# A change to a kernel

A Trainium2 kernel in raw Bass. Each change is traced through the code before it is run; then its result is given, and at the end why.

## The inputs

The reference program's inputs, by name, type and shape:

~~~text
x: float32 [3125, 128]
src: int32 [103125]
dst: int32 [103125]
edge_attr_32: float32 [103125, 32]
edge_weight: float32 [103125]
L0_gnn_W: float32 [32, 128]
L0_gnn_b: float32 [32]
L0_gnn_att_src: float32 [4, 32]
L0_gnn_att_dst: float32 [4, 32]
L2_gnn_w_in: float32 [128, 64]
L2_gnn_b_in: float32 [64]
L2_gnn_w_f1: float32 [32, 64]
L2_gnn_b_f1: float32 [64]
L2_gnn_w_f2: float32 [64, 64]
L2_gnn_b_f2: float32 [64]
L2_gnn_w_o1: float32 [64, 128]
L2_gnn_b_o1: float32 [128]
L2_gnn_w_o2: float32 [128, 128]
L2_gnn_b_o2: float32 [128]
L3_gnn_WQ: float32 [128, 128]
L3_gnn_bQ: float32 [128]
L3_gnn_WK: float32 [128, 128]
L3_gnn_bK: float32 [128]
L3_gnn_WV: float32 [128, 128]
L3_gnn_bV: float32 [128]
L3_gnn_WO: float32 [128, 128]
L3_gnn_bO: float32 [128]
L3_gnn_W1: float32 [128, 128]
L3_gnn_b1: float32 [128]
L3_gnn_W2: float32 [128, 128]
L3_gnn_b2: float32 [128]
L3_gnn_ln1_g: float32 [128]
L3_gnn_ln1_b: float32 [128]
L3_gnn_ln2_g: float32 [128]
L3_gnn_ln2_b: float32 [128]
~~~

## The kernel

This version passes the check below. Parts that the changes do not touch are left out, as marked.

~~~python
from contextlib import ExitStack
import math
import concourse.bass as bass
from concourse import mybir
F32 = mybir.dt.float32
BF16 = mybir.dt.bfloat16
F16 = mybir.dt.float16
I16 = mybir.dt.int16
I32 = mybir.dt.int32
U32 = mybir.dt.uint32
ALU = mybir.AluOpType
ACT = mybir.ActivationFunctionType
RMAX = bass.bass_isa.ReduceOp.max
RADD = bass.bass_isa.ReduceOp.add
AXX = mybir.AxisListType.X
SP_ENGINE = mybir.EngineType.SP
PE_ENGINE = mybir.EngineType.PE
P = 128
N = 3125
D = 128
E = 103125
NCH = 7
CH = 448
NP = NCH * CH
HALF = NP // 2
NB = 112
NBLK = NP // NB
BPC = CH // NB
TILES = -(-E // P)
LASTE = E - (TILES - 1) * P
G = 13
BODY = 2 * G
ITERS = TILES // BODY
IB = -(-TILES // P)
H0 = 4
O0 = 32
R = 32
F2 = 64
NH = 8
HD = D // NH
# ... lines 41 to 48 stand in the diff
WIN = 64
BPSUM = 512
FAR = 10000.0
CREDIT = BODY
assert TILES == ITERS * BODY
STEPS = [
# ... lines 55 to 58 left out
def ln_steps(n):
    return [f"{n}_mean", f"{n}_center", f"{n}_square", f"{n}_var", f"{n}_std", f"{n}_recip", f"{n}_out"]
def table_steps(n):
    return [f"{n}_{s}{q}" for q in range(NBLK // NCH) for s in ("mm", "cp")]
STEPS += ln_steps("ln0") + ["whT_mm", "whT_cp"] + table_steps("ta") + table_steps("tw")
STEPS += ["passA", "cnt_cp", "logit_pad", "logit_leaky", "logit_max", "logit_all", "logit_neg", "logit_exp",
# ... lines 65 to 71 stand in the diff
STEPS += ln_steps("ln4") + ["g1", "w1_mm", "w1_relu", "w2_mm", "w2_add"] + ln_steps("ln5") + ["g2", "x4"]
STEPS += [f"fin_{s}{q}" for q in range(NBLK // NCH) for s in ("mm", "cp")]
AT = {name: n + 1 for n, name in enumerate(STEPS)}
def build(nc, t, out):
    ctx = ExitStack()
    with ctx:
        def sb(name, shape, dt):
            return ctx.enter_context(nc.sbuf_tensor(name, shape, dt))
        def sem(name):
            return ctx.enter_context(nc.semaphore(name))
        tab_a = nc.dram_tensor("tab_a", (NP, 2 * H0), F32).ap()
        tab_w = nc.dram_tensor("tab_w", (NP, O0 + H0), F32).ap()
        tab_h = nc.dram_tensor("tab_h", (NP, D), F32).ap()
        tab_2 = nc.dram_tensor("tab_2", (NP, F2), F32).ap()
# ... lines 86 to 91 stand in the diff
            return ap.rearrange("p (c n) -> p c n", c=NCH)
        xT = sb("xT", [P, NP], F32)
        hT = sb("hT", [P, NP], F32)
        va = sb("va", [P, NP], F32)
        vb = sb("vb", [P, NP], F32)
        cnt = sb("cnt", [P, NP], F32)
        tabs = sb("tabs", [NB, NBLK, D], F32)
        EC = IB * P
        ew = sb("ew", [P, EC], F32)
        dst_key = sb("dst_key", [P, TILES], F16)
        src_key = sb("src_key", [P, TILES], F16)
        dst_idx = sb("dst_idx", [P, TILES], I16)
        src_idx = sb("src_idx", [P, TILES], I16)
        padneg = sb("padneg", [P, 1], F32)
        ed = sb("ed", [P, TILES * H0], F32)
        e4 = ed[:, :]
        ga = sb("ga", [P, 2, G, 2 * D], F32)
        gb = sb("gb", [P, 2, G, D], F32)
        msg = sb("msg", [P, G * D], F32)
        res = sb("res", [P, G * D], F32)
        parts = sb("parts", [P, 2, 3, G * D], BF16)
# ... lines 113 to 119 left out
            .rearrange("p (t s) -> p t s", s=3 * H0)
        lk = gb[:, :, :, :].rearrange("p a k f -> p (a k f)")[:, 0:TILES * H0]
        key_a = sb("key_a", [P, EC], BF16)
        key_b = sb("key_b", [P, EC], BF16)
# ... lines 124 to 130 stand in the diff
        onehot = sb("onehot", [P, 2, NP], BF16)
        alpha = sb("alpha", [P, G * H0], F32)
# ... lines 133 to 145 stand in the diff
        def small_bf():
            return small[:, :].bitcast(BF16)
        iota_i = vb[:, :].bitcast(I32)
        iota_h = sb("iota_h", [P, NP], F16)
        ident = sb("ident", [P, P], F32)
        avg = sb("avg", [P, P], F32)
        ones_bf = sb("ones_bf", [P, P], BF16)
        ident_bf = sb("ident_bf", [P, P], BF16)
        ones_row = sb("ones_row", [1, P], F32)
# ... lines 155 to 158 left out
        colred = sb("colred", [P, 4], F32)
# ... lines 160 to 168 left out
        w_f1 = sb("w_f1", [R, F2], F32)
        w_f2 = sb("w_f2", [F2, F2], F32)
# ... lines 171 to 175 left out
        ROW = {}
# ... lines 177 to 184 left out
        def col(name):
            n = COLS.index(name)
            k = t[name].shape[0]
            return cols[0:k, n:n + 1]
        node_step = sem("node_step")
# ... lines 190 to 202 left out
        attr_used = sem("attr_used")
        flt_T = sem("flt_T")
        flt_Tc = sem("flt_Tc")
        flt_h = sem("flt_h")
        flt_abs = sem("flt_abs")
        flt_exp = sem("flt_exp")
        flt_ln = sem("flt_ln")
# ... lines 210 to 215 stand in the diff
        def e4h_at(tile):
            return heads(ed[:, bass.ds(tile * H0, G * H0)])
        def exp_group(b):
            return parts[:, b, 0, 0:G * 3 * H0].rearrange("p (k h) -> p k h", k=G)
# ... lines 220 to 226 stand in the diff
        def parts_wide(b):
            return [parts[:, b, s, :].rearrange("p (k f) -> p k f", f=D) for s in range(3)]
        def parts_narrow(b):
# ... lines 230 to 244 stand in the diff
                    self.rest1 = sem(f"rest1_{q}")
                    self.part2 = sem(f"part2_{q}")
                if scores:
                    self.score = [sem(f"score{n}_{q}") for n in range(scores)]
                    self.weight = sem(f"weight_{q}")
                if local:
                    self.rows_in = [sem(f"rows_in0_{q}"), sem(f"rows_in1_{q}")]
                    self.rows_used = sem(f"rows_used_{q}")
                    self.turned = sem(f"turned_{q}")
                    self.turned_sb = sem(f"turned_sb_{q}")
                    self.local = sem(f"local_{q}")
            def have_rows(self, i):
                return (i + 1) * (16 * G * self.gathers)
        pA = Pass("A", 1, parts=False, local=True)
# ... lines 259 to 265 stand in the diff
        FULL = N // NB
        REST = N - FULL * NB
        LASTQ = NBLK // NCH - 1
        def begin(eng, name):
            if AT[name] > 1:
                eng.wait_ge(node_step, AT[name] - 1)
# ... lines 272 to 274 left out
        loads = [(tabs[:, 0:FULL, :], xv[0:FULL * NB, :].rearrange("(b p) f -> p b f", p=NB)),
# ... lines 276 to 287 left out
        def _(sp):
# ... lines 289 to 309 left out
            def store(table, width, stage, c0=0):
                sp.wait_ge(node_step, AT[stage])
                sp.dma_start(dram_tab(table)[:, :, c0:c0 + width], tabs[:, :, 0:width]).then_inc(tab_done, 16)
            def window_rows(q, table, c0, width, into):
                with sp.Fori(0, ITERS) as i:
                    for b in range(2):
                        sp.wait_ge(q.rows_used, i * 2 + (b + 1))
                        _, offs = nc.values_load_multi_w_load_instructions(
                            win_off[0:1, bass.ds((i * BODY + b * G) * 2, 2 * G)], engines=[SP_ENGINE],
                            min_val=0, max_val=NCH * BPSUM - WIN,
                            skip_runtime_bounds_check_because="windows() keeps them in the tile's chunk")
                        for k in range(G):
                            for w in range(2):
                                off = offs[2 * k + w]
                                row = nc.s_assert_within(
                                    off - (off // BPSUM) * (BPSUM - CH), 0, NP - WIN,
                                    skip_runtime_bounds_check_because="windows() keeps them among the nodes")
                                sp.dma_start(win_rows[w * WIN:(w + 1) * WIN, b, k, into:into + width],
                                             table[bass.ds(row, WIN), c0:c0 + width]).then_inc(q.rows_in[b], 16)
            store(tab_a, 2 * H0, f"ta_cp{LASTQ}")
            sp.wait_ge(cov_ready, 1)
            sp.wait_ge(tab_done, 16)
            with sp.If(sp.value_load(covered[0:1, 0:1], min_val=0, max_val=1)):
                window_rows(pA, tab_a, H0, H0, 0)
# ... lines 334 to 340 stand in the diff
                    sp.dma_start(gb[:, b, :, 0:R], av[bass.ds(first, G * P), :].rearrange("(k e) f -> e k f", e=P))\
                        .then_inc(attr_in[b], 16)
                else:
                    sp.dma_start(gb[:, b, 0:G - 1, 0:R],
# ... lines 345 to 350 left out
            with sp.Fori(1, ITERS - 1) as i:
                for b in range(2):
                    sp.wait_ge(attr_used, i * 2 + (b - 1))
                    attributes(b, i * (BODY * P) + b * G * P, P)
# ... lines 355 to 360 stand in the diff
            sp.wait_ge(node_step, AT[f"fin_cp{LASTQ}"])
            sp.dma_start(out[0:FULL * NB, :].rearrange("(b p) f -> p b f", p=NB), tabs[:, 0:FULL, :])\
                .then_inc(out_done, 16)
            sp.dma_start(out[FULL * NB:N, :], tabs[0:REST, FULL, :]).then_inc(out_done, 16)
            sp.wait_ge(out_done, 32)
        @block.gpsimd
        def _(pool):
            count = [0]
            def link(ins):
                count[0] += 1
                ins.then_inc(const_step, 1)
                pool.wait_ge(const_step, count[0])
            link(nc.gpsimd.memset(ident[:, :], 0.0))
            link(nc.gpsimd.affine_select(out=ident[:, :], in_=ident[:, :], compare_op=ALU.not_equal, fill=1.0,
                                         base=0, pattern=[[-1, P]], channel_multiplier=1))
            link(nc.gpsimd.memset(sel[:, :], 0.0))
            for m in range(3):
                link(nc.gpsimd.affine_select(out=sel[:, :], in_=sel[:, :], compare_op=ALU.not_equal, fill=1.0,
                                             base=-H0 * m, pattern=[[-1, H0]], channel_multiplier=1))
            link(nc.gpsimd.memset(headm[:, :], 1.0))
            link(nc.gpsimd.affine_select(out=headm[:, :], in_=headm[:, :], compare_op=ALU.is_ge, fill=0.0,
                                         base=0, pattern=[[-HD, NH]], channel_multiplier=1))
# ... lines 383 to 385 left out
            def gather(q, tables):
                pool.sem_inc(q.taken, 2)
                with pool.Fori(0, ITERS) as i:
                    for b in range(2):
                        pool.wait_ge(q.taken, i * 2 + (b + 1))
                        pool.nop(nofuse=True)
                        for table, idx, staged, buf, width in tables:
                            nc.gpsimd.tensor_copy(staged[:, b, :], idx[:, bass.ds(i * BODY + b * G, G)])\
                                .then_inc(q.idx_staged, 1)
                        pool.wait_ge(q.idx_staged, (i * 2 + (b + 1)) * len(tables))
                        pool.nop(nofuse=True)
                        for k in range(G):
                            for table, idx, staged, buf, width in tables:
                                nc.gpsimd.indirect_dma_start(
                                    buf[:, b, k, 0:width], None, table[:, :],
                                    bass.IndirectOffsetOnAxis(ap=staged[:, b, k:k + 1].bitcast(U32), axis=0))\
                                    .then_inc(q.gathered[b], 16)
            begin(pool, "win_flag")
            nc.gpsimd.partition_all_reduce(colred[:, 1:2], colred[:, 0:1], P, RMAX).then_inc(node_step, 1)
            by_src, by_dst = (src_idx, idx_a), (dst_idx, idx_b)
            pool.wait_ge(tab_done, 16)
            pool.wait_ge(node_step, AT["keys"])
# ... lines 408 to 412 left out
            begin(pool, "logit_all")
            nc.gpsimd.partition_all_reduce(colred[:, 1:2], colred[:, 0:1], P, RMAX).then_inc(node_step, 1)
            pool.wait_ge(tab_done, 32)
            gather(pC, [(tab_w, *by_src, ga, O0 + H0)])
# ... lines 417 to 423 stand in the diff
            nc.gpsimd.partition_all_reduce(zall[:, :], zsum[:, :], P, RADD).then_inc(node_step, 1)
        @block.scalar
        def _(act):
            def stage(name, *args, **kw):
                begin(act, name)
                nc.scalar.activation(*args, **kw).then_inc(node_step, 1)
# ... lines 430 to 432 left out
            def table(n, width, done):
                for r in range(LASTQ + 1):
# ... lines 435 to 437 left out
                    nc.scalar.activation(tabs[:, r * NCH:(r + 1) * NCH, 0:width], acc[0:NB, :, 0:width], ACT.Copy)\
                        .then_inc(node_step, 1)
            def turn_copy(q, i, b, s):
                k0, k1 = (0, WB) if s == 0 else (WB, G)
# ... lines 442 to 445 left out
            def split(q, i, b, source, widths):
                g1 = i * 2 + (b + 1)
                first, second = widths(b)[0:2]
                act.wait_ge(q.msg, g1)
                act.wait_ge(q.oh_used, i * BODY + (b * G + CREDIT - G))
                nc.scalar.activation(first, source(b), ACT.Copy).then_inc(q.part1, 1)
                act.wait_ge(q.rest1, g1)
                nc.scalar.activation(second, res_of(source(b)), ACT.Copy).then_inc(q.part2, 1)
# ... lines 454 to 469 left out
            with act.Fori(0, ITERS) as i:
                for b in range(2):
                    act.wait_ge(pB.oh_used, i * BODY + (b * G + CREDIT - G))
                    act.nop(nofuse=True)
                    nc.scalar.activation(exp_group(b), exp_parts[:, bass.ds(i * BODY + b * G, G), :], ACT.Copy)\
                        .then_inc(pB.part3, 1)
# ... lines 476 to 483 left out
            with act.Fori(0, ITERS) as i:
                for b in range(2):
                    act.wait_ge(pD.gathered[b], pD.have_rows(i))
                    act.wait_ge(pD.oh_used, i * BODY + (b * G + CREDIT - G))
                    nc.scalar.activation(parts_wide(b)[0], ga[:, b, :, 0:D], ACT.Copy).then_inc(pD.part1, 1)
                    act.wait_ge(pD.rest1, i * 2 + (b + 1))
# ... lines 490 to 514 stand in the diff
            stage("o1_abs", nodes(vb[:, :]), acc[:, :, 0:CH], ACT.Abs, bias=b_o1)
            stage("o1_exp", vb[:, :], vb[:, :], ACT.Exp, scale=-1.0)
            stage("o1_ln", vb[:, :], vb[:, :], ACT.Ln, bias=1.0)
            layernorm("ln3")
            table("tq", D, 4)
# ... lines 520 to 522 left out
            with act.Fori(0, ITERS) as i:
                for b in range(2):
                    g1 = i * 2 + (b + 1)
                    act.wait_ge(pF_all.score[3], g1)
                    nc.scalar.activation(ex[:, :, :], sc[:, :, :], ACT.Exp).then_inc(pF_all.weight, 1)
# ... lines 528 to 533 left out
        def _(dve):
            def step(ins):
                ins.then_inc(node_step, 1)
            def split(q, i, b, source, widths, credit=0):
                g1 = i * 2 + (b + 1)
                first, second, third = widths(b)
                dve.wait_ge(q.part1, g1)
                nc.vector.tensor_tensor(res_of(source(b)), source(b), first, ALU.subtract).then_inc(q.rest1, 1)
                dve.wait_ge(q.part2, g1)
                nc.vector.tensor_tensor(third, res_of(source(b)), second, ALU.subtract).then_inc(q.part3, 1)
                dve.wait_ge(q.part3, g1)
# ... lines 545 to 547 left out
            def onehot_tile(q, i, n, key):
                dve.wait_ge(q.oh_used, i * BODY + (n - 1 + CREDIT))
                nc.vector.tensor_scalar(onehot[:, n % 2, :], iota_h[:, :], key[:, bass.ds(i * BODY + n, 1)], None,
                                        ALU.is_equal).then_inc(q.oh_ready, 1)
# ... lines 552 to 577 left out
                def link(ins):
                    n[0] += 1
                    ins.then_inc(win_step, 1)
                    dve.wait_ge(win_step, n[0])
# ... lines 582 to 726 left out
            def edges_D(targets):
                with dve.Fori(0, ITERS) as i:
                    for b in range(2):
                        g1 = i * 2 + (b + 1)
                        first, second, third = parts_wide(b)
                        dve.wait_ge(pD.part1, g1)
                        nc.vector.tensor_tensor(res_of(msg_wide(b)), ga[:, b, :, 0:D], first, ALU.subtract)\
                            .then_inc(pD.rest1, 1)
                        dve.wait_ge(pD.part2, g1)
                        dve.sem_inc(pD.taken, 1)
                        nc.vector.tensor_tensor(third, res_of(msg_wide(b)), second, ALU.subtract).then_inc(pD.part3, 1)
                        dve.wait_ge(pD.part3, g1)
# ... lines 739 to 742 left out
            begin(dve, "mean_recip")
            step(nc.vector.reciprocal(cnt[:, :], cnt[:, :]))
            begin(dve, "mean_mul")
            step(nc.vector.tensor_tensor(nodes(va[:, :]), nodes(cnt[:, :]), acc[:, :, 0:CH], ALU.mult))
# ... lines 747 to 790 stand in the diff
            begin(dve, "x3")
            step(nc.vector.scalar_tensor_tensor(out=nodes(xT[:, :]), in0=acc[:, :, 0:CH], scalar=col("L2_gnn_b_o2"),
                                                in1=nodes(xT[:, :]), op0=ALU.add, op1=ALU.add))
            layernorm("ln3", xT[:, :], True)
            begin(dve, "passF")
            def edges_F(targets):
                with dve.Fori(0, ITERS) as i:
                    for b in range(2):
                        g1 = i * 2 + (b + 1)
                        dve.wait_ge(pF_all.gathered[b], pF_all.have_rows(i))
                        nc.vector.tensor_tensor(msg[:, :].rearrange("p (k f) -> p k f", f=D), gb[:, b, :, :],
                                                ga[:, b, :, 0:D], ALU.mult).then_inc(pF_all.score[0], 1)
                        dve.wait_ge(pF_all.score[0], g1)
# ... lines 804 to 806 left out
                        dve.wait_ge(pF_all.score[1], g1)
                        nc.vector.tensor_scalar(sc[:, :, :], sc[:, :, :], 1.0 / math.sqrt(HD), 5.0, ALU.mult, ALU.min)\
                            .then_inc(pF_all.score[2], 1)
                        dve.wait_ge(pF_all.score[2], g1)
# ... lines 811 to 853 left out
        def _(pe):
# ... lines 855 to 877 left out
            def open_acc(rows_out):
                for c in range(NCH):
                    mm(acc[0:rows_out, c, 0:CH], zero_bf[:, 0:rows_out], zero_bf[:, :], start=True, stop=False)
# ... lines 881 to 884 left out
            def scatter_tile(q, stationaries, i, b, k):
                n = b * G + k
                pe.wait_ge(q.oh_ready, i * BODY + (n + 1))
                for st in stationaries(b, k):
                    for c in range(NCH):
                        ins = mm(acc[0:st.shape[1], c, 0:CH], st, onehot[:, n % 2, c * CH:(c + 1) * CH],
                                 start=False, stop=False)
                ins.then_inc(q.oh_used, 1)
            def all_nodes(q, stationaries):
                with pe.Fori(0, ITERS) as i:
                    for b in range(2):
                        if stationaries is not counting:
                            pe.wait_ge(q.part3, i * 2 + (b + 1))
                        for k in range(G):
                            scatter_tile(q, stationaries, i, b, k)
# ... lines 900 to 965 left out
            def narrow(b, k):
                return [parts[:, b, 0, k * D:(k + 1) * D], parts[:, b, 1, k * F2:(k + 1) * F2]]
# ... lines 968 to 973 left out
            for name, staged in (("dst_T", stage_f), ("ka_T", va), ("kb_T", vb), ("src_T", stage_f), ("w_T", stage_f)):
                begin(pe, name)
                if staged is not stage_f:
                    staged = staged[:, 0:EC].rearrange("p (b e) -> p b e", e=P)
                for j in range(IB):
                    ins = nc.tensor.transpose(acc[:, j, 0:P], staged[:, j, :], ident[:, :])
                ins.then_inc(node_step, 1)
            begin(pe, "wT_T")
            nc.tensor.transpose(small[0:O0, 0:2 * H0], att[:, :], ident[0:2 * H0, 0:2 * H0])
            nc.tensor.transpose(small[:, 64:64 + O0], w0[:, :], ident[0:O0, 0:O0]).then_inc(node_step, 1)
# ... lines 984 to 990 left out
            for blk in range(NBLK):
                ins = mm(small[0:NB, blk * H0:(blk + 1) * H0], va[0:3 * H0, blk * NB:(blk + 1) * NB], sel[:, :],
                         start=True, stop=True)
            ins.then_inc(node_step, 1)
            scatter("passC", wide, P, pC, pC, lambda: in_windows(pC, wide))
            layernorm("ln1", xT)
            table("th", hT, None)
# ... lines 998 to 1046 stand in the diff
            layernorm("ln3", xT)
            for n, name in ((0, "tq"), (1, "tk"), (2, "tv")):
                table(name, hT, wsq[:, n, :], ROW["L3_gnn_b" + "QKV"[n]])
            scatter("passF", wide, P, pF_all, pF_all, lambda: in_windows(pF_all, wide))
            dense("wo_mm", wsq[:, 3, :], va)
# ... lines 1052 to 1076 left out
~~~

## The check

Each version is built for the chip and then run in the instruction-level simulator with its race detector on. The run must end, and the outputs must be finite and agree with the reference within bounds. A version can fail by a data race, a semaphore race, a deadlock, NaN or inf, wrong values, a read of memory that it has not written, or a refusal by the build. The simulator fills memory that was never written with NaN and refuses most reads of bytes that still belong to an earlier tile.

## Change 1, to the kernel above

~~~diff
--- before.py
+++ after.py
@@ -41,8 +41,8 @@
 SUB = 4
 SUBS = [(k, min(SUB, G - k)) for k in range(0, G, SUB)]
 NSUB = len(SUBS)
-AHEAD = 3
-assert NSUB * AHEAD < G
+ROWM = F2 + 1
+GE = G * P
 EPS = 1e-5
 LOG2 = float(math.log(2.0))
 BIG = 1e30
@@ -65,7 +65,7 @@
           "exp_b1", "exp_r1", "exp_b2", "exp_b3"]
 STEPS += ["passB", "den_cp", "den_mm", "den_eps", "den_recip", "passC", "x1"]
 STEPS += ln_steps("ln1") + table_steps("th") + ["passD", "mean_max", "mean_recip", "mean_mul", "x2"]
-STEPS += ln_steps("ln2") + table_steps("t2") + ["passE", "agg_cp", "o1_mm"]
+STEPS += ln_steps("ln2") + table_steps("t2") + ["before", "counts", "counts_mm", "places", "filters", "passE", "agg_cp", "o1_mm"]
 STEPS += ["o1_relu", "o1_abs", "o1_exp", "o1_ln", "o1_sum", "o2_mm", "x3"]
 STEPS += ln_steps("ln3") + table_steps("tq") + table_steps("tk") + table_steps("tv") + ["passF"]
 STEPS += ["z_sum", "z_all", "z_recip", "z_head", "z_red", "att_cp", "wo_mm", "wo_add"]
@@ -86,6 +86,7 @@
         tab_q = nc.dram_tensor("tab_q", (NP, D), F32).ap()
         win_d = nc.dram_tensor("win_d", (IB * P, 2), I16).ap()
         tab_kv = nc.dram_tensor("tab_kv", (NP, 2 * D), F32).ap()
+        tab_m = nc.dram_tensor("tab_m", (TILES * P, ROWM), F32).ap()
         acc = ctx.enter_context(nc.psum_tensor("acc", [P, NCH, 512], F32))
         small = ctx.enter_context(nc.psum_tensor("small", [P, 512], F32))
         def nodes(ap):
@@ -124,7 +125,7 @@
         win_off = sb("win_off", [1, 2 * TILES], I16)
         covered = sb("covered", [1, 1], I32)
         iota_w = sb("iota_w", [P, WIN], BF16)
-        wtmp = sb("wtmp", [P, 16, IB], F32)
+        wtmp = sb("wtmp", [P, 8, IB], F32)
         win_st = sb("win_st", [P, IB, 2], I16)
         idx_a = sb("idx_a", [P, 2, G], I32)
         idx_b = sb("idx_b", [P, 2, G], I32)
@@ -133,13 +134,33 @@
         ex = sb("ex", [P, G, NH], F32)
         exv = sb("exv", [P, G, NH], F32)
         zacc = sb("zacc", [P, G, NH], F32)
-        attrT, hid, hid_r, hid_e = (vb[0:rows_, n * SUB * P:(n + 1) * SUB * P]
+        attrT, hid, hid_r, hid_e = ([v[0:rows_, n * SUB * P:(n + 1) * SUB * P] for v in (va, vb)]
                                     for n, rows_ in enumerate((R, F2, F2, F2)))
+        mrows = cnt[:, 0:2 * G * ROWM].rearrange("p (a k f) -> p a k f", a=2, f=ROWM)
+        before = cnt[:, 2 * G * ROWM:2 * G * ROWM + P]
+        place_i = ed[:, 0:TILES].bitcast(I32)
+        place_f = ed[:, TILES:2 * TILES]
+        halves = ed[:, 2 * TILES:4 * TILES].bitcast(F16)
+        blk_of, rank, mask, sums = (halves[:, n * TILES:(n + 1) * TILES] for n in range(4))
+        mask_off = ed[:, 3 * TILES:4 * TILES]
+        blk_at = cnt[:, 2 * G * ROWM + P:]
+        counts, offs, total, first_of = (blk_at[:, n * NBLK:(n + 1) * NBLK] for n in range(4))
+        NG = 2 * ITERS
+        glim, blk_a, blk_b, blk_ch, blk_off, base_sa, base_sb = (
+            blk_at[:, 4 * NBLK + n * NG:4 * NBLK + (n + 1) * NG] for n in range(7))
+        place_g = idx_b
+        srows = ga[:, :, :, :].rearrange("p a k f -> p a (k f)")[:, :, 0:G * ROWM].rearrange("p a (k f) -> p a k f", f=ROWM)
+        more = blk_at[:, 4 * NBLK + 7 * NG:]
+        blk_offs = more[0:1, 0:NG].bitcast(I16)
+        covered_s = sb("covered_s", [1, 1], I32)
+        key_s = more[:, NG:NG + G].bitcast(F16).rearrange("p (w k) -> p w k", w=2)
         oh_flat = onehot[:, :, :].rearrange("p a n -> p (a n)")
         def onehot_wins(b):
             return oh_flat[:, b * G * 2 * WIN:(b + 1) * G * 2 * WIN].rearrange("p (k w n) -> p k w n", w=2, n=WIN)
         def onehot_win(b, w):
             return onehot_wins(b)[:, :, w, :]
+        def onehot_blks(b, w):
+            return oh_flat[:, (b * 2 + w) * G * NB:(b * 2 + w + 1) * G * NB].rearrange("p (k n) -> p k n", n=NB)
         ohT = va[:, 0:G * P]
         win_rows = gb
         WB = G // 2 + 1
@@ -210,6 +231,11 @@
         flt_hid = sem("flt_hid")
         flt_W = sem("flt_W")
         flt_m = sem("flt_m")
+        place_step = sem("place_step")
+        keys_made = sem("keys_made")
+        rows_made = sem("rows_made")
+        rows_sent = [sem("rows_sent0"), sem("rows_sent1")]
+        SENT = 16 * G * ITERS
         def heads(ap):
             return ap.rearrange("p (t h) -> p t h", h=H0)
         e4h, lkh = heads(e4), heads(lk)
@@ -220,7 +246,7 @@
         def msg_wide(b):
             return msg[:, :].rearrange("p (k f) -> p k f", f=D)
         def msg_narrow(b):
-            return msg[:, 0:G * F2].rearrange("p (k f) -> p k f", f=F2)
+            return srows[:, b, :, 0:F2]
         def res_of(m):
             f = m.shape[2]
             return res[:, 0:G * f].rearrange("p (k f) -> p k f", f=f)
@@ -230,15 +256,17 @@
             both = parts[:, b, 0, :].rearrange("p (k f) -> p k f", f=D)
             return [both[:, :, 0:F2], both[:, :, F2:D], parts[:, b, 1, 0:G * F2].rearrange("p (k f) -> p k f", f=F2)]
         class Pass:
-            def __init__(self, q, gathers, parts=True, local=False, scores=0):
-                self.oh_ready = sem(f"oh_ready_{q}")
-                self.oh_used = sem(f"oh_used_{q}")
+            def __init__(self, q, gathers, parts=True, local=False, scores=0, scatters=True, loads=False):
+                if scatters:
+                    self.oh_ready = sem(f"oh_ready_{q}")
+                    self.oh_used = sem(f"oh_used_{q}")
+                    self.part3 = sem(f"part3_{q}")
                 self.gathers = gathers
+                if gathers or loads:
+                    self.gathered = [sem(f"gathered0_{q}"), sem(f"gathered1_{q}")]
+                    self.taken = sem(f"taken_{q}")
                 if gathers:
                     self.idx_staged = sem(f"idx_staged_{q}")
-                    self.gathered = [sem(f"gathered0_{q}"), sem(f"gathered1_{q}")]
-                    self.taken = sem(f"taken_{q}")
-                self.part3 = sem(f"part3_{q}")
                 if parts:
                     self.msg = sem(f"msg_{q}")
                     self.part1 = sem(f"part1_{q}")
@@ -259,7 +287,8 @@
         pB = Pass("B", 0, parts=False)
         pC = Pass("C", 1, scores=1)
         pD = Pass("D", 1)
-        pE = Pass("E", 1)
+        pM = Pass("M", 1, parts=False, scatters=False)
+        pE = Pass("E", 0, loads=True)
         pA_all = Pass("A_all", 2, parts=False)
         pF_all = Pass("F_all", 2, scores=4)
         block = ctx.enter_context(nc.Block())
@@ -334,7 +363,7 @@
             store(tab_w, O0 + H0, "den_recip")
             store(tab_h, D, f"th_cp{LASTQ}")
             store(tab_2, F2, f"t2_cp{LASTQ}")
-            begin(sp, "passE")
+            begin(sp, "filters")
             av = t["edge_attr_32"]
             def attributes(b, first, edges):
                 if b == 0:
@@ -355,6 +384,15 @@
             for b in range(2):
                 sp.wait_ge(attr_used, (ITERS - 1) * 2 + b - 1)
                 attributes(b, (ITERS - 1) * BODY * P + b * G * P, LASTE)
+            begin(sp, "passE")
+            for b in range(2):
+                sp.wait_ge(rows_sent[b], SENT)
+            with sp.Fori(0, ITERS) as i:
+                for b in range(2):
+                    sp.wait_ge(pE.taken, i * 2 + (b + 1))
+                    sp.dma_start(srows[:, b, :, :].rearrange("p k f -> p (k f)"),
+                                 tab_m[bass.ds(i * (BODY * P) + b * GE, GE), :].rearrange("(p k) f -> p (k f)", k=G))\
+                        .then_inc(pE.gathered[b], 16)
             store(tab_q, D, f"tq_cp{LASTQ}")
             store(tab_kv, D, f"tk_cp{LASTQ}", 0)
             store(tab_kv, D, f"tv_cp{LASTQ}", D)
@@ -417,7 +455,47 @@
             pool.wait_ge(tab_done, 48)
             gather(pD, [(tab_h, *by_src, ga, D)])
             pool.wait_ge(tab_done, 64)
-            gather(pE, [(tab_2, *by_dst, ga, F2)])
+            begin(pool, "before")
+            link(nc.gpsimd.memset(before, 1.0))
+            nc.gpsimd.affine_select(out=before, in_=before, compare_op=ALU.is_ge, fill=0.0, base=-1,
+                                    pattern=[[1, P]], channel_multiplier=-1).then_inc(node_step, 1)
+            def fetch(i, b):
+                pool.wait_ge(pM.taken, i * 2 + (b + 1))
+                pool.nop(nofuse=True)
+                nc.gpsimd.tensor_copy(idx_a[:, b, :], dst_idx[:, bass.ds(i * BODY + b * G, G)])\
+                    .then_inc(pM.idx_staged, 1)
+                pool.wait_ge(pM.idx_staged, i * 4 + FETCHES[b])
+                pool.nop(nofuse=True)
+                for k in range(G):
+                    nc.gpsimd.indirect_dma_start(
+                        ga[:, b, k, 0:F2], None, tab_2[:, :],
+                        bass.IndirectOffsetOnAxis(ap=idx_a[:, b, k:k + 1].bitcast(U32), axis=0))\
+                        .then_inc(pM.gathered[b], 16)
+            def send(i, b, staged):
+                pool.wait_ge(rows_made, i * 2 + (b + 1))
+                pool.nop(nofuse=True)
+                nc.gpsimd.tensor_copy(place_g[:, b, :], place_i[:, bass.ds(i * BODY + b * G, G)])\
+                    .then_inc(pM.idx_staged, 1)
+                pool.wait_ge(pM.idx_staged, i * 4 + staged)
+                pool.nop(nofuse=True)
+                for k in range(G):
+                    nc.gpsimd.indirect_dma_start(
+                        tab_m[:, :], bass.IndirectOffsetOnAxis(ap=place_g[:, b, k:k + 1].bitcast(U32), axis=0),
+                        mrows[:, b, k, :], None).then_inc(rows_sent[b], 16)
+            FETCHES = (1, 2)
+            begin(pool, "filters")
+            pool.sem_inc(pM.taken, 2)
+            fetch(0, 0)
+            with pool.Fori(0, ITERS - 1) as i:
+                fetch(i, 1)
+                send(i, 0, 3)
+                fetch(i + 1, 0)
+                send(i, 1, 5)
+            fetch(ITERS - 1, 1)
+            send(ITERS - 1, 0, 3)
+            send(ITERS - 1, 1, 4)
+            begin(pool, "passE")
+            pool.sem_inc(pE.taken, 2)
             pool.wait_ge(tab_done, 16 * 7)
             gather(pF_all, [(tab_kv, *by_src, ga, 2 * D), (tab_q, *by_dst, gb, D)])
             begin(pool, "z_all")
@@ -490,25 +568,37 @@
                     nc.scalar.activation(parts_wide(b)[1], res_of(msg_wide(b)), ACT.Copy).then_inc(pD.part2, 1)
             layernorm("ln2")
             table("t2", F2, 3)
+            begin(act, "filters")
+            with act.Fori(0, ITERS) as i:
+                for b in range(2):
+                    def attr_copy(s):
+                        n1 = i * (2 * NSUB) + (b * NSUB + s + 1)
+                        k = SUBS[s][1]
+                        act.wait_ge(flt_T, n1)
+                        nc.scalar.activation(attrT[s % 2][:, 0:k * P], acc[0:R, s % 2, 0:k * P], ACT.Copy)\
+                            .then_inc(flt_Tc, 1)
+                    attr_copy(0)
+                    for s, (k0, k) in enumerate(SUBS):
+                        n1 = i * (2 * NSUB) + (b * NSUB + s + 1)
+                        relu, e = hid_r[s % 2][:, 0:k * P], hid_e[s % 2][:, 0:k * P]
+                        act.wait_ge(flt_h, n1)
+                        hidden = acc[0:F2, 2 + s % 2, 0:k * P]
+                        nc.scalar.activation(e, hidden, ACT.Abs, bias=col("L2_gnn_b_f1")).then_inc(flt_abs, 1)
+                        nc.scalar.activation(relu, hidden, ACT.Relu, bias=col("L2_gnn_b_f1"))
+                        if s + 1 < NSUB:
+                            attr_copy(s + 1)
+                        act.wait_ge(flt_abs, n1)
+                        nc.scalar.activation(e, e, ACT.Exp, scale=-1.0).then_inc(flt_exp, 1)
+                        act.wait_ge(flt_exp, n1)
+                        nc.scalar.activation(e, e, ACT.Ln, bias=1.0).then_inc(flt_ln, 1)
             begin(act, "passE")
             with act.Fori(0, ITERS) as i:
                 for b in range(2):
-                    for s, (k0, k) in enumerate(SUBS):
-                        n1 = i * (2 * NSUB) + (b * NSUB + s + 1)
-                        act.wait_ge(flt_T, n1)
-                        nc.scalar.activation(attrT[:, 0:k * P], small[0:R, 0:k * P], ACT.Copy).then_inc(flt_Tc, 1)
-                        act.wait_ge(flt_h, n1)
-                        nc.scalar.activation(hid_e[:, 0:k * P], small[0:F2, 0:k * P], ACT.Abs,
-                                             bias=col("L2_gnn_b_f1")).then_inc(flt_abs, 1)
-                        nc.scalar.activation(hid_r[:, 0:k * P], small[0:F2, 0:k * P], ACT.Relu,
-                                             bias=col("L2_gnn_b_f1"))
-                        act.wait_ge(flt_abs, n1)
-                        nc.scalar.activation(hid_e[:, 0:k * P], hid_e[:, 0:k * P], ACT.Exp, scale=-1.0)\
-                            .then_inc(flt_exp, 1)
-                        act.wait_ge(flt_exp, n1)
-                        nc.scalar.activation(hid_e[:, 0:k * P], hid_e[:, 0:k * P], ACT.Ln, bias=1.0)\
-                            .then_inc(flt_ln, 1)
-                    split(pE, i, b, msg_narrow, parts_narrow)
+                    act.wait_ge(pE.gathered[b], (i + 1) * 16)
+                    act.wait_ge(pE.oh_used, i * BODY + (b * G + CREDIT - G))
+                    nc.scalar.activation(parts_narrow(b)[0], msg_narrow(b), ACT.Copy).then_inc(pE.part1, 1)
+                    act.wait_ge(pE.rest1, i * 2 + (b + 1))
+                    nc.scalar.activation(parts_narrow(b)[1], res_of(msg_narrow(b)), ACT.Copy).then_inc(pE.part2, 1)
             stage("agg_cp", nodes(va[:, :]), acc[:, :, 0:CH], ACT.Copy)
             b_o1 = col("L2_gnn_b_o1")
             stage("o1_relu", nodes(va[:, :]), acc[:, :, 0:CH], ACT.Relu, bias=b_o1)
@@ -747,44 +837,134 @@
             begin(dve, "x2")
             step(nc.vector.tensor_tensor(xT[:, :], xT[:, :], va[:, :], ALU.add))
             layernorm("ln2", xT[:, :], True)
+            placed = [0]
+            def link(ins):
+                placed[0] += 1
+                ins.then_inc(place_step, 1)
+                dve.wait_ge(place_step, placed[0])
+            link(nc.vector.tensor_scalar(blk_of, src_idx[:, :], float(NB), None, ALU.is_ge))
+            for j in range(2, NBLK):
+                link(nc.vector.scalar_tensor_tensor(out=blk_of, in0=src_idx[:, :], scalar=float(j * NB), in1=blk_of,
+                                                    op0=ALU.is_ge, op1=ALU.add))
+            nc.vector.memset(place_f, 1.0)
+            link(nc.vector.memset(rank, 0.0))
+            for j in range(NBLK):
+                link(nc.vector.tensor_scalar(mask, blk_of, float(j), None, ALU.is_equal))
+                link(nc.vector.tensor_tensor_scan(sums, place_f, mask, 0.0, ALU.mult, ALU.add))
+                link(nc.vector.tensor_tensor(mask, mask, sums, ALU.mult))
+                nc.vector.tensor_copy(counts[:, j:j + 1], sums[:, TILES - 1:TILES])
+                link(nc.vector.tensor_tensor(rank, rank, mask, ALU.add))
+            begin(dve, "counts")
+            step(nc.vector.tensor_scalar(place_f, rank, -1.0, None, ALU.add))
+            begin(dve, "places")
+            link(nc.vector.tensor_scalar(total, small[:, P:P + NBLK], float(D), None, ALU.mult))
+            link(nc.vector.memset(mask_off[:, 0:NBLK], 1.0))
+            link(nc.vector.tensor_tensor_scan(first_of, mask_off[:, 0:NBLK], total, 0.0, ALU.mult, ALU.add))
+            link(nc.vector.tensor_tensor(first_of, first_of, total, ALU.subtract))
+            link(nc.vector.tensor_tensor(offs, first_of, small[:, 0:NBLK], ALU.add))
+            for j in range(NBLK):
+                link(nc.vector.tensor_scalar(mask_off, blk_of, float(j), offs[:, j:j + 1], ALU.is_equal, ALU.mult))
+                link(nc.vector.tensor_tensor(place_f, place_f, mask_off, ALU.add))
+            link(nc.vector.tensor_copy(place_i, place_f))
+            link(nc.vector.tensor_reduce(colred[:, 0:1], total[:, 1:NBLK - 1], AXX, ALU.min))
+            link(nc.vector.tensor_scalar(covered_s[:, :], colred[0:1, 0:1], GE - 1.5, None, ALU.is_ge))
+            for blk, at_place in ((blk_a, 0), (blk_b, GE - 1)):
+                link(nc.vector.tensor_scalar(glim, iota_h[:, 0:NG], float(HALF), float(GE), ALU.add, ALU.mult))
+                if at_place:
+                    link(nc.vector.tensor_scalar(glim, glim, float(at_place), None, ALU.add))
+                link(nc.vector.tensor_scalar(blk, glim, first_of[:, 1:2], None, ALU.is_ge))
+                for j in range(2, NBLK):
+                    link(nc.vector.scalar_tensor_tensor(out=blk, in0=glim, scalar=first_of[:, j:j + 1], in1=blk,
+                                                        op0=ALU.is_ge, op1=ALU.add))
+            for w, blk in enumerate((blk_a, blk_b)):
+                link(nc.vector.tensor_scalar(blk_ch, blk, float(BPC), None, ALU.is_ge))
+                for c in range(2, NCH):
+                    link(nc.vector.scalar_tensor_tensor(out=blk_ch, in0=blk, scalar=float(c * BPC), in1=blk_ch,
+                                                        op0=ALU.is_ge, op1=ALU.add))
+                link(nc.vector.tensor_scalar(blk_off, blk, float(NB), None, ALU.mult))
+                link(nc.vector.scalar_tensor_tensor(out=blk_off, in0=blk_ch, scalar=float(BPSUM - CH), in1=blk_off,
+                                                    op0=ALU.mult, op1=ALU.add))
+                link(nc.vector.tensor_copy(blk_offs[:, :].rearrange("o (g w) -> o g w", w=2)[:, :, w], blk_off[0:1, :]))
+            link(nc.vector.tensor_scalar(base_sa, blk_a, float(NB), None, ALU.mult))
+            link(nc.vector.tensor_tensor(base_sb, blk_a, blk_b, ALU.is_equal))
+            link(nc.vector.tensor_scalar(base_sb, base_sb, 4.0 * NBLK, None, ALU.mult))
+            link(nc.vector.tensor_tensor(base_sb, base_sb, blk_b, ALU.add))
+            step(nc.vector.tensor_scalar(base_sb, base_sb, float(NB), None, ALU.mult))
+            begin(dve, "filters")
+            def messages(i, first):
+                for b in range(2):
+                    if not first:
+                        dve.wait_ge(rows_sent[b], i * (16 * G))
+                        dve.nop(nofuse=True)
+                    nc.vector.tensor_copy(mrows[:, b, :, F2], src_key[:, bass.ds(i * BODY + b * G, G)])
+                    for s, (k0, kn) in enumerate(SUBS):
+                        n1 = i * (2 * NSUB) + (b * NSUB + s + 1)
+                        dve.wait_ge(flt_ln, n1)
+                        nc.vector.scalar_tensor_tensor(
+                            out=hid[s % 2][:, 0:kn * P], in0=hid_r[s % 2][:, 0:kn * P], scalar=-LOG2,
+                            in1=hid_e[s % 2][:, 0:kn * P], op0=ALU.add, op1=ALU.add).then_inc(flt_hid, 1)
+                        if s == 0:
+                            dve.wait_ge(pM.gathered[b], pM.have_rows(i))
+                        dve.wait_ge(flt_W, n1)
+                        dve.nop(nofuse=True)
+                        for j in range(kn):
+                            k = k0 + j
+                            ins = nc.vector.scalar_tensor_tensor(
+                                out=mrows[:, b, k, 0:F2], in0=acc[:, 4 + s % 2, j * F2:(j + 1) * F2],
+                                scalar=ew[:, bass.ds(i * BODY + (b * G + k), 1)], in1=ga[:, b, k, 0:F2],
+                                op0=ALU.mult, op1=ALU.mult)
+                        ins.then_inc(flt_m, 1)
+                    dve.wait_ge(flt_m, i * (2 * NSUB) + (b + 1) * NSUB)
+                    dve.sem_inc(rows_made, 1)
+                    dve.sem_inc(pM.taken, 1)
+            messages(0, True)
+            with dve.Fori(1, ITERS) as i:
+                messages(i, False)
+            dve.wait_ge(rows_made, 2 * ITERS)
+            dve.sem_inc(node_step, 1)
             begin(dve, "passE")
-            def filter_messages(i, b, s):
-                n1 = i * (2 * NSUB) + (b * NSUB + s + 1)
-                k0, kn = SUBS[s]
-                dve.wait_ge(flt_ln, n1)
-                nc.vector.scalar_tensor_tensor(out=hid[:, 0:kn * P], in0=hid_r[:, 0:kn * P], scalar=-LOG2,
-                                               in1=hid_e[:, 0:kn * P], op0=ALU.add, op1=ALU.add).then_inc(flt_hid, 1)
-                if s == 0:
-                    dve.wait_ge(pE.gathered[b], pE.have_rows(i))
-                dve.wait_ge(flt_W, n1)
-                dve.nop(nofuse=True)
-                for j in range(kn):
-                    k = k0 + j
-                    ins = nc.vector.scalar_tensor_tensor(
-                        out=msg[:, k * F2:(k + 1) * F2], in0=small[:, j * F2:(j + 1) * F2],
-                        scalar=ew[:, bass.ds(i * BODY + (b * G + k), 1)], in1=ga[:, b, k, 0:F2],
-                        op0=ALU.mult, op1=ALU.mult)
-                ins.then_inc(flt_m, 1)
-            def messages_done(i, b):
-                dve.wait_ge(flt_m, i * (2 * NSUB) + ((b + 1) * NSUB + 1))
-                dve.sem_inc(pE.msg, 1)
-                dve.sem_inc(pE.taken, 1)
-                split(pE, i, b, msg_narrow, parts_narrow)
-            def edges_E(i, last):
-                for b in range(2):
-                    ahead = None if last and b == 1 else (i + b, 1 - b)
-                    for k in range(G):
-                        onehot_tile(pE, i, b * G + k, src_key)
-                        if ahead and k % AHEAD == AHEAD - 1 and k // AHEAD < NSUB:
-                            filter_messages(*ahead, k // AHEAD)
-                    if ahead:
-                        messages_done(*ahead)
-            for s in range(NSUB):
-                filter_messages(0, 0, s)
-            messages_done(0, 0)
-            with dve.Fori(0, ITERS - 1) as i:
-                edges_E(i, False)
-            edges_E(ITERS - 1, True)
+            def parts_E(i, b):
+                g1 = i * 2 + (b + 1)
+                first, second, third = parts_narrow(b)
+                dve.wait_ge(pE.part1, g1)
+                nc.vector.tensor_tensor(res_of(msg_narrow(b)), msg_narrow(b), first, ALU.subtract)\
+                    .then_inc(pE.rest1, 1)
+                dve.wait_ge(pE.part2, g1)
+                nc.vector.tensor_tensor(third, res_of(msg_narrow(b)), second, ALU.subtract).then_inc(pE.part3, 1)
+                dve.wait_ge(pE.part3, g1)
+            def edges_E():
+                with dve.Fori(0, ITERS) as i:
+                    for b in range(2):
+                        dve.wait_ge(pE.gathered[b], (i + 1) * 16)
+                        for w, base in enumerate((base_sa, base_sb)):
+                            ins = nc.vector.tensor_scalar(key_s[:, w, :], srows[:, b, :, F2],
+                                                          base[:, bass.ds(i * 2 + b, 1)], None, ALU.subtract)
+                        ins.then_inc(keys_made, 1)
+                        dve.wait_ge(keys_made, i * 2 + (b + 1))
+                        dve.wait_ge(pE.oh_used, i * BODY + (b * G + CREDIT - G))
+                        for w in range(2):
+                            ins = nc.vector.tensor_tensor(
+                                onehot_blks(b, w), iota_h[:, 0:NB].unsqueeze(1).broadcast_to([P, G, NB]),
+                                key_s[:, w, :].unsqueeze(2).broadcast_to([P, G, NB]), ALU.is_equal)
+                        ins.then_inc(pE.oh_ready, 1)
+                        parts_E(i, b)
+                        dve.sem_inc(pE.taken, 1)
+            def edges_E_all():
+                with dve.Fori(0, ITERS) as i:
+                    for b in range(2):
+                        dve.wait_ge(pE.gathered[b], (i + 1) * 16)
+                        parts_E(i, b)
+                        for k in range(G):
+                            n = b * G + k
+                            dve.wait_ge(pE.oh_used, i * BODY + (n - 1 + CREDIT))
+                            ins = nc.vector.tensor_scalar(onehot[:, n % 2, :], iota_h[:, :], srows[:, b, k, F2:F2 + 1],
+                                                          None, ALU.is_equal).then_inc(pE.oh_ready, 1)
+                        dve.wait_ge(pE.oh_ready, i * BODY + (b + 1) * G)
+                        dve.sem_inc(pE.taken, 1)
+            with dve.If(dve.value_load(covered_s[0:1, 0:1], min_val=0, max_val=1)):
+                edges_E()
+            with dve.Else():
+                edges_E_all()
             begin(dve, "o1_sum")
             step(nc.vector.scalar_tensor_tensor(out=va[:, :], in0=va[:, :], scalar=-LOG2, in1=vb[:, :],
                                                 op0=ALU.add, op1=ALU.add))
@@ -998,49 +1178,53 @@
             scatter("passD", wide, P, pD, pD, lambda: in_windows(pD, wide))
             layernorm("ln2", xT)
             table("t2", hT, w_in[:, :], ROW["L2_gnn_b_in"])
-            def attr_T(i, b, s):
-                n1 = i * (2 * NSUB) + (b * NSUB + s + 1)
+            begin(pe, "counts_mm")
+            mm(small[:, 0:NBLK], before, counts, start=True, stop=True)
+            mm(small[:, P:P + NBLK], avg[:, :], counts, start=True, stop=True).then_inc(node_step, 1)
+            def attr_T(b, s):
                 k0, kn = SUBS[s]
-                if s == 0:
+                for j in range(kn):
+                    ins = nc.tensor.transpose(acc[0:R, s % 2, j * P:(j + 1) * P], gb[:, b, k0 + j, 0:R], ident[:, :])
+                ins.then_inc(flt_T, 1)
+            begin(pe, "filters")
+            with pe.Fori(0, ITERS) as i:
+                for b in range(2):
                     pe.wait_ge(attr_in[b], (i + 1) * (16 * (b + 1)))
-                pe.wait_ge(flt_m, n1)
-                for j in range(kn):
-                    ins = nc.tensor.transpose(small[0:R, j * P:(j + 1) * P], gb[:, b, k0 + j, 0:R], ident[:, :])
-                ins.then_inc(flt_T, 1)
-            def attr_hidden(i, b, s):
-                n1 = i * (2 * NSUB) + (b * NSUB + s + 1)
-                kn = SUBS[s][1]
-                pe.wait_ge(flt_Tc, n1)
-                if s == NSUB - 1:
-                    pe.sem_inc(attr_used, 1)
-                mm(small[0:F2, 0:kn * P], w_f1[:, :], attrT[:, 0:kn * P], start=True, stop=True).then_inc(flt_h, 1)
-            def attr_filter(i, b, s):
-                n1 = i * (2 * NSUB) + (b * NSUB + s + 1)
-                kn = SUBS[s][1]
-                pe.wait_ge(flt_hid, n1)
-                for j in range(kn):
-                    o = small[:, j * F2:(j + 1) * F2]
-                    mm(o, ones_row[0:1, :], ROW["L2_gnn_b_f2"], start=True, stop=False)
-                    ins = mm(o, hid[:, j * P:(j + 1) * P], w_f2[:, :], start=False, stop=True)
-                ins.then_inc(flt_W, 1)
-            def edges_E(i, last):
-                for b in range(2):
-                    ahead = None if last and b == 1 else (i + b, 1 - b)
-                    pe.wait_ge(pE.part3, i * 2 + (b + 1))
-                    for k in range(G):
-                        if ahead and k // AHEAD < NSUB:
-                            (attr_T, attr_hidden, attr_filter)[k % AHEAD](*ahead, k // AHEAD)
-                        scatter_tile(pE, narrow, i, b, k)
+                    attr_T(b, 0)
+                    for s, (k0, kn) in enumerate(SUBS):
+                        n1 = i * (2 * NSUB) + (b * NSUB + s + 1)
+                        pe.wait_ge(flt_Tc, n1)
+                        if s == NSUB - 1:
+                            pe.sem_inc(attr_used, 1)
+                        mm(acc[0:F2, 2 + s % 2, 0:kn * P], w_f1[:, :], attrT[s % 2][:, 0:kn * P], start=True, stop=True)\
+                            .then_inc(flt_h, 1)
+                        if s + 1 < NSUB:
+                            attr_T(b, s + 1)
+                        pe.wait_ge(flt_hid, n1)
+                        for j in range(kn):
+                            o = acc[:, 4 + s % 2, j * F2:(j + 1) * F2]
+                            mm(o, ones_row[0:1, :], ROW["L2_gnn_b_f2"], start=True, stop=False)
+                            ins = mm(o, hid[s % 2][:, j * P:(j + 1) * P], w_f2[:, :], start=False, stop=True)
+                        ins.then_inc(flt_W, 1)
             begin(pe, "passE")
-            pe.sem_inc(flt_m, 1)
+            open_acc(P)
             pe.sem_inc(pE.oh_used, CREDIT)
-            open_acc(P)
-            for s in range(NSUB):
-                for part in (attr_T, attr_hidden, attr_filter):
-                    part(0, 0, s)
-            with pe.Fori(0, ITERS - 1) as i:
-                edges_E(i, False)
-            edges_E(ITERS - 1, True)
+            with pe.If(pe.value_load(covered_s[0:1, 0:1], min_val=0, max_val=1)):
+                with pe.Fori(0, ITERS) as i:
+                    _, offs = nc.values_load_multi_w_load_instructions(
+                        blk_offs[0:1, bass.ds(i * 4, 4)], engines=[PE_ENGINE], min_val=0, max_val=NCH * BPSUM - NB,
+                        skip_runtime_bounds_check_because="blocks of nodes by their number")
+                    for b in range(2):
+                        pe.wait_ge(pE.oh_ready, i * 2 + (b + 1))
+                        pe.wait_ge(pE.part3, i * 2 + (b + 1))
+                        for k in range(G):
+                            for st in narrow(b, k):
+                                for w in range(2):
+                                    ins = mm(acc_row[0:st.shape[1], bass.ds(offs[2 * b + w], NB)], st,
+                                             onehot_blks(b, w)[:, k, :], start=False, stop=False)
+                        ins.then_inc(pE.oh_used, G)
+            with pe.Else():
+                all_nodes(pE, narrow)
             close_acc(P)
             dense("o1_mm", w_o1[:, :], va)
             dense("o2_mm", w_o2[:, :], va)
~~~

### Trace

1. Hunks in order.
   - Constants: AHEAD goes; ROWM = 65 and GE = 1664 arrive.
   - STEPS: "before", "counts", "counts_mm", "places" and "filters" are inserted ahead of "passE".
   - DRAM: `tab_m` [103168, 65] is added.
   - `wtmp` shrinks from 16 to 8 planes.
   - Views: attrT/hid/hid_r/hid_e become pairs over va and vb. `mrows`, `before`, `counts`, `blk_*` (except `blk_of`, which is in `halves`), `key_s` lie on `cnt`; `place_*`, `halves` on `ed`; `srows` on `ga`; `place_g` on `idx_b`. `covered_s` is new.
   - Semaphores: place_step, keys_made, rows_made, rows_sent[2]. `Pass` gains `scatters` and `loads`; pM is new and pE loses its gathers.
   - SP: attributes run under "filters"; then loads of `tab_m` into `srows`.
   - Pool: `fetch`/`send` replace gather(pE).
   - ScalarE: filters use acc banks 0-3, followed by splits for pass E.
   - VectorE: a counting sort by block of source, messages, and two forms of edges_E.
   - PE: counts_mm, filters on acc banks 0-5, a windowed scatter under `pe.If`.

2. Sizes. TILES = ceil(103125/128) = 806, ITERS = 31, NSUB = 4 (4, 4, 4, 1), NBLK = 28, NG = 62. In `cnt` (3136 columns), mrows take 2*13*65 = 1690 and before ends at 1818, leaving 1318. Then 4*28 + 7*62 = 546 leaves 772 for `more`, where blk_offs uses 62 and key_s 13. In `ed` (3224 columns), place_i is 0-805, place_f 806-1611, and halves 1612-3223 hold four fp16 runs of 806. mask_off starts at 2418, which is the start of `mask`, so blk_of and rank survive it. Each fits. For va and vb the four slices end at 4*512 = 2048, below 3136.

3. Is the sort ordered? Each dependent VectorE instruction goes through `link`, which waits `place_step` for its own count, or, as the last of "counts" and of "places", through `step`, whose `node_step` increment the next `begin` on VectorE covers. `nc.vector.memset(place_f, 1.0)` and the copy into `counts` carry no increment, but each precedes a linked instruction on VectorE's strict FIFO. `counts_mm` waits for "counts", and "places" waits for "counts_mm", so `small` is written before VectorE reads it. `before` is filled in Pool's "before" step, ahead of both. The two matmuls write columns 0-27 and 128-155 of one bank, each a complete group; the Trainium skill's PSUM page says that the first_mm of the second clears bits and not data. Closed.

4. The filter pipeline between PE, ScalarE and VectorE, for b = 0. attr_T(0, 0) writes bank 0 and raises flt_T to 1; ScalarE copies and raises flt_Tc to 1; PE's `w_f1` matmul into bank 2 raises flt_h to 1, and PE transposes s = 1 into bank 1 before `pe.wait_ge(flt_hid, n1)`. ScalarE does Abs, Relu, attr_copy(1), Exp and Ln, giving flt_ln = 1. VectorE writes hid and raises flt_hid to 1, PE writes bank 4 and raises flt_W to 1, VectorE reads it and raises flt_m. No cycle here.
   Reuse of bank 4 at s = 2: PE waits flt_hid 3, which VectorE issues after the s = 0 reads. Reuse of hid_e[0] at s = 2: ScalarE waits flt_h 3, which PE issues after waiting flt_hid 2. Closed.
   The old `pe.sem_inc(flt_m, 1)` goes, and the VectorE wait is now `i * (2 * NSUB) + (b + 1) * NSUB` = 4 at (0, 0) and 8 at (0, 1), equal to the increments. Closed.

5. Buffers of pM. `pool.sem_inc(pM.taken, 2)` credits two fetches. fetch(i, b) waits 2i + b + 1: 1 for (0, 0), 2 for (0, 1), 3 for (1, 0), which is met after VectorE finishes (0, 0). That is the release of ga[:, 0]. `place_g` slot b is rewritten only after rows_made for the next trip, which VectorE raises after waiting rows_sent[b] for the earlier one. Closed.

6. Do the `pM.idx_staged` waits match what Pool has raised? Every fetch and every send has one tensor_copy with `.then_inc(pM.idx_staged, 1)`; in the printed code no other instruction raises this semaphore, since pM is not passed to `gather`. `fetch` waits `i * 4 + FETCHES[b]` with `FETCHES = (1, 2)`; `send` waits `i * 4 + staged`. By hand:
   - fetch(0, 0): raised to 1, waits 0*4 + 1 = 1. Met.
   - loop i = 0, fetch(0, 1): raised to 2, waits 0*4 + 2 = 2. Met.
   - send(0, 0, 3): raised to 3, waits 3. Met once rows_made reaches 1.
   - fetch(1, 0): raised to 4, waits (0 + 1)*4 + 1 = 5.
   - send(0, 1, 5): would raise to 5, but it stands after the wait for 5 on the same queue.

   So the wait in fetch(1, 0) asks for an increment that the next call on the same engine would give.

7. Could anything else supply that fifth increment? The copies belong to Pool alone, and the Pool sequencer stands at `pool.wait_ge(pM.idx_staged, i * 4 + FETCHES[b])`. Is the offset perhaps right for another order of calls? If send(i, 1) preceded fetch(i + 1, 0), the count there would be 5. The printed loop is `fetch(i, 1)`, `send(i, 0, 3)`, `fetch(i + 1, 0)`, `send(i, 1, 5)`, so the count is 4i + 4 against a wait of 4i + 5. The constants of the two sends, 3 and 5, agree with this order, which puts the fetch between them at 4. The stop comes on the first trip and on every schedule.

8. What the other engines do then. VectorE has consumed (0, 0) and goes on to (0, 1), whose rows fetch(0, 1) gathered; it raises rows_made to 2. At (1, 0) it waits `rows_sent[0]` for 208, which send(0, 0)'s 13 DMAs supply, and goes on to `dve.wait_ge(pM.gathered[b], pM.have_rows(i))` for 416, while only 208 have come. VectorE stops there, PE stops on flt_hid for the next sub-group, and ScalarE and SP follow. "passE" is never begun.

9. Remaining places. The middle trip (i = 15) would show the same gap, 64 against 65. At the end, fetch(30, 1) would have count 122 and waits 122, send(30, 0, 3) 123, send(30, 1, 4) 124; these match, so the fault is confined to fetch(i + 1, 0). Pass E loads wait both `rows_sent[b]` for SENT = 16*13*31 = 6448, the full count of each, which would order the tab_m reads after the scatters. Key columns: src_key goes into column 64 of mrows and comes back as `srows[..., F2]`; padding rows are handled in lines left out. The users of the smaller `wtmp` lie in lines left out, so nothing rests on it.

10. Could an earlier failure come first? The sort's operands are SBUF, or PSUM with one PSUM tensor input, on VectorE. Pool touches only SBUF. The PSUM accesses in the filters are ordered by step 4. `tensor_tensor_scan` writes fp16 counts of at most 806, exact in value; a builder's objection to the dtype cannot be settled from the printed lines.

11. Ranking. The self-wait in fetch(1, 0) is certain on every schedule and is met in the first trip of the "filters" loop, before any pass E line runs. A refusal by the build is a small residual. The forecast is a hang: Pool waits for `idx_staged` 5 with 4 raised.

Verdict before the run: it deadlocks (chance of passing: 3 in 100).

### Result

The version deadlocked.

~~~text
DeadlockException: Deadlock detected!
simulate(): machine quiescent with 39 timeline(s) still parked — deadlock:
  core 0 I-11935: parked on SemWait { wait: SyncWait { sync_type: semaphore, id: 115, ant_name: Some("attr_used"), wait_mode: sem_ge_reg, wait_value: None, wait_reg: Some("SP_tmp_951") }, receive_overhead_ns: 0 }
  core 0 I-1808: parked on SemWait { wait: SyncWait { sync_type: semaphore, id: 173, ant_name: Some("idx_staged_M"), wait_mode: sem_ge_reg, wait_value: None, wait_reg: Some("Pool_tmp_1805") }, receive_overhead_ns: 8 }
  core 0 I-2482: parked on SemWait { wait: SyncWait { sync_type: semaphore, id: 118, ant_name: Some("flt_h"), wait_mode: sem_ge_reg, wait_value: None, wait_reg: Some("Activation_tmp_2473") }, receive_overhead_ns: 8 }
  core 0 I-4907: parked on SemWait { wait: SyncWait { sync_type: semaphore, id: 170, ant_name: Some("gathered0_M"), wait_mode: sem_ge_reg, wait_value: None, wait_reg: Some("DVE_tmp_4903") }, receive_overhead_ns: 11 }
  core 0 I-9649: parked on SemWait { wait: SyncWait { sync_type: semaphore, id: 122, ant_name: Some("flt_hid"), wait_mode: sem_ge_reg, wait_value: None, wait_reg: Some("PE_tmp_9640") }, receive_overhead_ns: 29 }
[cut]
~~~

## Trying a fix

Steps 6 and 7 found this fault. The message, which is cut after five parked waits, shows Pool on `idx_staged_M`: `fetch(1, 0)` asks for 5 with 4 raised. VectorE on `gathered0_M` and the others follow. Each fetch needs its own count: 1 before the loop, 4i + 2, then 4(i + 1).

~~~diff
--- before.py
+++ after.py
@@ -460,10 +460,10 @@
             nc.gpsimd.affine_select(out=before, in_=before, compare_op=ALU.is_ge, fill=0.0, base=-1,
                                     pattern=[[1, P]], channel_multiplier=-1).then_inc(node_step, 1)
-            def fetch(i, b):
+            def fetch(i, b, staged):
                 pool.wait_ge(pM.taken, i * 2 + (b + 1))
                 pool.nop(nofuse=True)
                 nc.gpsimd.tensor_copy(idx_a[:, b, :], dst_idx[:, bass.ds(i * BODY + b * G, G)])\
                     .then_inc(pM.idx_staged, 1)
-                pool.wait_ge(pM.idx_staged, i * 4 + FETCHES[b])
+                pool.wait_ge(pM.idx_staged, i * 4 + staged)
                 pool.nop(nofuse=True)
                 for k in range(G):
@@ -483,14 +483,13 @@
                         tab_m[:, :], bass.IndirectOffsetOnAxis(ap=place_g[:, b, k:k + 1].bitcast(U32), axis=0),
                         mrows[:, b, k, :], None).then_inc(rows_sent[b], 16)
-            FETCHES = (1, 2)
             begin(pool, "filters")
             pool.sem_inc(pM.taken, 2)
-            fetch(0, 0)
+            fetch(0, 0, 1)
             with pool.Fori(0, ITERS - 1) as i:
-                fetch(i, 1)
+                fetch(i, 1, 2)
                 send(i, 0, 3)
-                fetch(i + 1, 0)
+                fetch(i + 1, 0, 0)
                 send(i, 1, 5)
-            fetch(ITERS - 1, 1)
+            fetch(ITERS - 1, 1, 2)
             send(ITERS - 1, 0, 3)
             send(ITERS - 1, 1, 4)
~~~

In trip i the copies raise the count to 4i + 2, 4i + 3, 4i + 4 and 4i + 5, and the waits now ask for exactly these; `fetch(0, 0, 1)` still waits for its own copy, which a common constant 0 would have skipped. The tail stays at 122, 123 and 124. The patch adds no buffer. The remaining risk is a fault in pass E or in the sorted places, which the stop kept from running. Chance of passing: 80 in 100.

The patched version passed the check.

The pass confirms that the wait in `fetch(i + 1, 0)` was the only fault that the check meets; the patched version was not run on a chip. The patch cures it and gives up nothing: the order of calls stays, and the later waits still ask for Pool's own last copy. The forecast says "in the sorted places, which the stop kept from running", but "places" ends before "filters" begins, so the places were already computed.

## Why change 1 failed

The deciding rule comes from the code: a queue cannot pass a wait whose only remaining increment it issues later. Before the change one helper, `gather`, raised and awaited its semaphore, with `(i * 2 + (b + 1)) * len(tables)` equal to the copies made so far. A chip would hang too; the Trainium skill's page on debugging hangs lists unsatisfiable semaphore waits as a cause.

The trace in hindsight. Step 6 decided it. Step 8 foretold the other parked engines: the message shows VectorE and PE on the semaphores that the trace named, and ScalarE and SP parked as well, on semaphores that step 8 did not name. The pass of the patched version settles step 10's doubt about `tensor_tensor_scan` on fp16 as far as the build and check go. Step 9 left the padding rows and the other users of `wtmp` open, since those lines are left out; the trace named no second fault, and the run showed none.

To carry over. When two helpers on one queue share a counting semaphore and are interleaved across loop trips, count the increments in call order at every call, including the one made with `i + 1`, and compare with the value waited for.
